# A change to a kernel

A Trainium2 kernel in raw Bass. Each change is traced through the code before it is run; then its result is given, and at the end why.

## The inputs

From the reference program:

~~~python
kernel_name = 'mk_metaformer_d2_conv_nhwc256_r4_c0e1d2'
~~~

The reference program's inputs, by name, type and shape:

~~~text
x: float32 [32, 16, 16, 64]
L0_conv_w1: float32 [3, 3, 64, 64]
L0_conv_b1: float32 [64]
L0_conv_w2: float32 [3, 3, 64, 64]
L0_conv_b2: float32 [64]
L0_ffn_router_w: float32 [8, 64]
L0_ffn_w1: float32 [8, 64, 64]
L0_ffn_b1: float32 [8, 64]
L0_ffn_w2: float32 [8, 64, 64]
L0_ffn_b2: float32 [8, 64]
L1_conv_Wd: float32 [8, 64, 64]
L1_conv_Wc: float32 [64, 512]
L1_conv_bc: float32 [64]
L1_ffn_Wr: float32 [64, 8]
L1_ffn_br: float32 [8]
L1_ffn_W1: float32 [8, 64, 64]
L1_ffn_b1: float32 [8, 64]
L1_ffn_g1: float32 [8, 64]
L1_ffn_be1: float32 [8, 64]
L1_ffn_m1: float32 [8, 64]
L1_ffn_v1: float32 [8, 64]
L1_ffn_W2: float32 [8, 64, 64]
L1_ffn_b2: float32 [8, 64]
L1_ffn_g2: float32 [8, 64]
L1_ffn_be2: float32 [8, 64]
L1_ffn_m2: float32 [8, 64]
L1_ffn_v2: float32 [8, 64]
L1_ffn_Wo: float32 [8, 64, 64]
L1_ffn_bo: float32 [8, 64]
~~~

## The kernel

This version passes the check below. Parts that the changes do not touch are left out, as marked.

~~~python
from contextlib import ExitStack
import concourse.bass as bass
from concourse import mybir
ALU = mybir.AluOpType
ACT = mybir.ActivationFunctionType
AX = mybir.AxisListType
F32 = mybir.dt.float32
F32R = mybir.dt.float32r
P = 128
B, H, W, C = 32, 16, 16, 64
E = 8
T = 4
NP = B // 2
KP = E // 2
CH = P * T
NB = NP // 2
T2 = 2 * T
# ... lines 18 to 21 left out
LAG = 4
NM = NB + LAG
# ... lines 24 to 28 left out
ROW = {name: KP * n for n, name in enumerate(VECS)}
ROW_GB1 = KP * len(VECS)
# ... lines 31 to 34 left out
def wait(eng, sem, value):
    if isinstance(value, int) and value <= 0:
        return
    eng.wait_ge(sem, value)
# ... lines 39 to 42 left out
def metaformer_kernel(nc, a, out):
    ctx = ExitStack()
    with ctx:
        def sb(name, shape, dt=F32):
            return ctx.enter_context(nc.sbuf_tensor(name, shape, dt))
# ... lines 48 to 51 left out
        bank = [ctx.enter_context(nc.psum_tensor(f"bank{i}", [P, 512], F32)) for i in range(8)]
# ... lines 53 to 55 left out
        xs_ffn = sb("xs_ffn", [P, NB, T2 * P], F32R)
# ... lines 57 to 61 left out
        sel_f = sb("sel_f", [P, KP, P])
        sel = sb("sel", [P, KP, P], F32R)
        rank = sb("rank", [P, E])
        neg_half = sb("neg_half", [P, 16])
        pos_half = sb("pos_half", [P, 16])
        eps_vec = sb("eps_vec", [P, 2 * T2])
# ... lines 68 to 74 left out
        w2 = sb("w2", [P, KP, C])
# ... lines 76 to 84 left out
        f2 = sb("f2", [P, KP, P])
        fo = sb("fo", [P, KP, C])
# ... lines 87 to 89 left out
        bn1 = sb("bn1", [P, 2, KP])
        bn2 = sb("bn2", [P, 3, KP])
        bn_t = sb("bn_t", [P, 4, KP])
        stats = sb("stats", [P, 16, 6])
        mv2 = sb("mv", [P, 2, 16, 2])
        mv = mv2[:, 0]
        veps = sb("veps", [P, 16])
        rstd = sb("rstd", [P, 16])
# ... lines 98 to 103 left out
        rtrace = sb("rtrace", [P, NP])
        trm = sb("trm", [P, NP])
        root = sb("root", [P, NP])
        Ac = sb("Ac", [P, NP, C])
        YZ = sb("YZ", [P, NP, 2, C])
        Zd = sb("Zd", [P, NP, P])
        Td = sb("Td", [P, NP, P])
        u_sum = sb("u_sum", [P, NP])
        u_own = sb("u_own", [P, NP, 2])
        z_own = sb("z_own", [P, NP, 2])
        yv = sb("yv", [C, 4, NP, 2])
        g1 = sb("g1", [C, NP * 2])
        g2 = sb("g2", [C, NP, 2])
        gsig = sb("gsig", [P, NP])
        gspread = sb("gspread", [P, NP, C])
        xc = sb("xc", [P, T2, C])
        xnb = sb("xnb", [P, 2, T2, C])
        hl = sb("hl", [P, T2, 2, C], F32R)
        xs = sb("xs", [P, 2, T2 * P], F32R)
        cs = sb("cs", [P, T2 * P], F32R)
        act = sb("act", [P, 2, CH])
        scaled = sb("scaled", [P, 2, CH])
        yTs = sb("yTs", [P, 2, 2 * P])
        lg = sb("lg", [P, T2, E])
        tmp = sb("tmp", [P, T2, E])
        one1 = sb("one1", [P, T2, E])
        one2 = sb("one2", [P, T2, E])
        m12 = sb("m12", [P, 8, T2])
        cw = sb("cw", [P, T2, E])
# ... lines 133 to 138 stand in the diff
        fsum = sb("fsum", [P, T2, C])
        feat = Td[:, 8:10, :].rearrange("p i (u c) -> p (i u) c", u=2)
        featT = Td[0:C, 0:4, :].rearrange("p i n -> p (i n)")
        fl = sb("fl", [P, 4, T, E])
        fm = sb("fm", [P, 4, T])
        whl = sb("whl", [P, T, 2, E], F32R)
        wT = sb("wT", [2 * E, T * P], F32R)
        wspread = YZ[:, :, :, :].rearrange("p (k i) t c -> p k (i t c)", k=KP)
        b2sel = sb("b2sel", [P, KP, 2, E])
        u16 = sb("u16", [2 * E, C])
        ctab = sb("ctab", [P, T * C])
        S = sem
        x_in = [S(f"x_in{g}") for g in range(NG)]
        w_gate, w_moe, w_conv, w_ffn, w_vec = S("w_gate"), S("w_moe"), S("w_conv"), S("w_ffn"), S("w_vec")
        consts, consts_v, zeroed = S("consts"), S("consts_v"), S("zeroed")
        vecs_ready, cols_ready = S("vecs_ready"), S("cols_ready")
        w_hi, w_lo, f2_scaled, b2_sel, diag_zero = (S(n) for n in ("w_hi", "w_lo", "f2_scaled", "b2_sel", "diag_zero"))
        bn_step, bn_pow, s2_spread = S("bn_step"), S("bn_pow"), S("s2_spread")
        conv_wT, conv_wTs, conv_v, conv_vs = S("conv_wT"), S("conv_wTs"), S("conv_v"), S("conv_vs")
        a_stats, a_mv, a_veps, a_rstd, a_xc, a_xn = (S(n) for n in ("a_stats", "a_mv", "a_veps", "a_rstd", "a_xc", "a_xn"))
        a_rsum, a_rmean, a_xcc, a_sq, a_xT, a_xTs, a_gram = (S(n) for n in ("a_rsum", "a_rmean", "a_xcc", "a_sq", "a_xT", "a_xTs", "a_gram"))
        a_trace, a_rtr, a_trm, a_root, a_A, a_Z0, a_Zd, a_P0, a_Y0 = (S(n) for n in ("a_trace", "a_rtr", "a_trm", "a_root", "a_A", "a_Z0", "a_Zd", "a_P0", "a_Y0"))
        n_P, n_T, n_YZ, n_C, n_Z = (S(n) for n in ("n_P", "n_T", "n_YZ", "n_C", "n_Z"))
        a_us, a_u, a_zu, a_zus, a_w, a_yi, a_y = (S(n) for n in ("a_us", "a_u", "a_zu", "a_zus", "a_w", "a_yi", "a_y"))
        g_c1, g_r1, g_c2, g_s, g_sp, g_G, g_done = (S(n) for n in ("g_c1", "g_r1", "g_c2", "g_s", "g_sp", "g_G", "g_done"))
        m_gx, m_x1, m_st, m_mv, m_ve, m_rs, m_xc, m_xn, m_hi, m_lo, m_xr = (S("m_" + n) for n in ("gx", "x1", "st", "mv", "ve", "rs", "xc", "xn", "hi", "lo", "xr"))
        m_X, m_xs, m_L, m_route, m_C, m_cs, m_cb, m_z, m_act, m_sc, m_l2, m_y, m_yT, m_yo, m_res = (
            S("m_" + n) for n in ("X", "xs", "L", "route", "C", "cs", "cb", "z", "act", "sc", "l2", "y", "yT", "yo", "res"))
        c_st, c_mv, c_ve, c_rs, c_xc, c_xn, c_hi, c_lo, c_X, c_xp, c_cv, c_cvs, c_bk, c_r2 = (
            S("c_" + n) for n in ("st", "mv", "ve", "rs", "xc", "xn", "hi", "lo", "X", "xp", "cv", "cvs", "bk", "r2"))
# ... lines 169 to 174 stand in the diff
        a_sqj, m_tanh, m_chl, m_gx0 = S("a_sqj"), S("m_tanh"), S("m_chl"), S("m_gx0")
        x_dram = a["x"].rearrange("b h w c -> (b h w c)").rearrange("(i p n) -> p i n", p=P, n=T * C)
        o_dram = out.rearrange("b h w c -> (b h w c)").rearrange("(i p n) -> p i n", p=P, n=T * C)
        def blk(t, b):
            return t[:, bass.ds(2 * b, 2), :].rearrange("p i (t c) -> p (i t) c", c=C)
        def slots(g):
            return slice(0 if g < NB else T2, T2 if g < LAG else 2 * T2)
        STEPS = 2 * ROUNDS
        def ns_group(n):
            return 2 * (n // STEPS) + n % 2
        def ns_last(n):
            return n % STEPS >= STEPS - 2
        def z_moves(n):
            return sum(not ns_last(m) for m in range(n))
        GRAM_BANK, Y0_BANK = (0, 1, 6, 6), (2, 3, 6, 6)
        HP = NP // 2
        COL_ZU, COL_W, COL_C1, COL_C2 = 0, 2 * NP, 4 * NP, 6 * NP
        COL_VECS = 8 * NP
        def halves(j):
            return slice(C * j, C * (j + 1))
        def on_diag(t, gr, j):
            return t[halves(j), GP * gr:GP * (gr + 1), halves(j)]
        block = ctx.enter_context(nc.Block())
        @block.sync
        def _(sp):
            for g in range(NG):
                sp.dma_start(x[:, GP * g:GP * (g + 1), :], x_dram[:, GP * g:GP * (g + 1), :]).then_inc(x_in[g], 16)
            sp.dma_start(gw1[:, :], a["L0_conv_w1"][1, 1]).then_inc(w_gate, 16)
            sp.dma_start(gw2[:, :], a["L0_conv_w2"][1, 1]).then_inc(w_gate, 16)
            sp.wait_ge(zeroed, 3)
            for name in VECS:
                sp.dma_start(vec_rows[ROW[name]:ROW[name] + KP, :],
# ... lines 207 to 220 left out
            for half in range(2):
# ... lines 222 to 224 left out
                sp.dma_start(fo[s, :, :], a["L1_ffn_Wo"].rearrange("(k two) h c -> two h k c", two=2)[half]).then_inc(w_ffn, 16)
            for part in range(2):
                sp.dma_start(bo[E * part:E * (part + 1), :], a["L1_ffn_bo"]).then_inc(w_ffn, 16)
# ... lines 228 to 236 left out
        def _(pool):
            g = nc.gpsimd
            g.memset(neg_half[:, :], -0.5).then_inc(consts, 1)
            g.memset(pos_half[:, :], 0.5).then_inc(consts, 1)
            g.memset(eps_vec[:, 0:T2], EPS_C).then_inc(consts, 1)
            g.memset(eps_vec[:, T2:2 * T2], EPS_T).then_inc(consts, 1)
# ... lines 243 to 268 left out
            for base in (0, -E):
                pool.wait_ge(consts, n)
                fill(sel_f[:, :, :].rearrange("p k (u h) -> p k u h", u=2), 1.0, base, [[-2, KP], [-1, 2], [0, C]]).then_inc(consts, 1)
                n += 1
            pool.wait_ge(zeroed, 3)
            def tok_rstd(gr):
                pool.wait_ge(a_mv, gr + 1)
                wait(pool, a_rstd, gr)
                g.tensor_scalar(veps[:, :], mv2[:, gr % 2, :, 1], EPS_C, None, ALU.add).then_inc(a_veps, 1)
                pool.wait_ge(a_veps, gr + 1)
                wait(pool, a_xn, gr)
                g.tensor_tensor(rstd[:, :], veps[:, :], neg_half[:, :], ALU.pow).then_inc(a_rstd, 1)
            def centre_rows(gr):
# ... lines 282 to 284 left out
                g.tensor_tensor(xcc[gr % 2][:, :, :], xn[:, GP * gr:GP * (gr + 1), :],
                                rep(rmean[:, gr % 2, :].rearrange("p (n o) -> p n o", o=1), 2, M), ALU.subtract).then_inc(a_xcc, 1)
# ... lines 287 to 295 left out
            g.tensor_tensor(root[:, :], trm[:, :], pos_half[:, :], ALU.pow).then_inc(a_root, 1)
# ... lines 297 to 301 left out
            col = lambda name: cols[:, ROW[name]:ROW[name] + KP]
            for i, n in enumerate("12"):
                g.tensor_scalar(bn_t[:, 2 * i, :], col("L1_ffn_v" + n), EPS_BN, None, ALU.add).then_inc(bn_step, 1)
            for i in range(2):
                pool.wait_ge(bn_step, i + 1)
                g.tensor_tensor(bn_t[:, 2 * i + 1, :], bn_t[:, 2 * i, :], neg_half[:, 0:KP], ALU.pow).then_inc(bn_pow, 1)
            for i, (n, bn) in enumerate((("1", bn1), ("2", bn2))):
                pool.wait_ge(bn_pow, i + 1)
                k = 2 + 4 * i
                g.tensor_tensor(bn[:, 0, :], bn_t[:, 2 * i + 1, :], col("L1_ffn_g" + n), ALU.mult).then_inc(bn_step, 1)
                g.tensor_tensor(bn_t[:, 2 * i, :], col("L1_ffn_b" + n), col("L1_ffn_m" + n), ALU.subtract).then_inc(bn_step, 1)
                pool.wait_ge(bn_step, k + 2)
                g.tensor_tensor(bn_t[:, 2 * i + 1, :], bn_t[:, 2 * i, :], bn[:, 0, :], ALU.mult).then_inc(bn_step, 1)
# ... lines 315 to 317 left out
            g.tensor_scalar(bn2[:, 2, :], bn2[:, 1, :], -1.0, None, ALU.mult).then_inc(bn_step, 1)
            for i, (lo, src, high) in enumerate(((router[:, 1, :], cols[:, ROW_ROUTER:NROWS], router[:, 0, :]),
# ... lines 320 to 322 left out
                g.tensor_tensor(lo, src, high.bitcast(F32), ALU.subtract).then_inc(w_lo, 1)
            def moe_x1(b):
# ... lines 325 to 327 left out
                gx = blk(xn, b).rearrange("p (i t) c -> p i t c", t=T)
                gb = rep(gate[:, 2 * b:2 * b + 2, :].rearrange("p i (o c) -> p i o c", o=1), 2, T)
                g.tensor_tensor(gx, gx, gb, ALU.mult).then_inc(m_gx, 1)
                pool.wait_ge(m_gx, b)
                g.tensor_tensor(blk(x, b), blk(x, b), blk(xn, b), ALU.add).then_inc(m_x1, 1)
            def moe_rstd(b):
                if b >= NB:
                    return
                pool.wait_ge(m_mv, b + 1)
                wait(pool, m_rs, b)
                g.tensor_scalar(veps[:, 0:T2], mv[:, 0:T2, 1], EPS_T, None, ALU.add).then_inc(m_ve, 1)
                pool.wait_ge(m_ve, b + 1)
                wait(pool, m_xn, b)
                g.tensor_tensor(rstd[:, 0:T2], veps[:, 0:T2], neg_half[:, 0:T2], ALU.pow).then_inc(m_rs, 1)
            def moe_sub(b):
                if b >= NB:
                    return
                pool.wait_ge(m_xn, b)
                g.tensor_tensor(xc[:, :, :], blk(x, b), rep(mv[:, 0:T2, 0].rearrange("p (n o) -> p n o", o=1), 2, C),
                                ALU.subtract).then_inc(m_xc, 1)
            def moe_mult(b):
# ... lines 349 to 352 left out
                pool.wait_ge(m_hi, b - 1)
                pool.wait_ge(m_lo, b - 1)
                pool.wait_ge(m_xr, b - 1)
                g.tensor_tensor(xnb[:, b % 2], xc[:, :, :], rep(rstd[:, 0:T2].rearrange("p (n o) -> p n o", o=1), 2, C),
                                ALU.mult).then_inc(m_xn, 1)
            def moe_low(b):
                if b >= NB:
                    return
                pool.wait_ge(m_hi, b + 1)
                g.tensor_tensor(hl[:, :, 1, :], xnb[:, b % 2], hl[:, :, 0, :].bitcast(F32), ALU.subtract).then_inc(m_lo, 1)
                g.tensor_tensor(blk(x, b), blk(x, b), xnb[:, b % 2], ALU.add).then_inc(m_xr, 1)
            moe_x1(1)
            moe_rstd(0)
            moe_low(0)
            moe_rstd(1)
            moe_x1(2)
            moe_low(1)
            moe_rstd(2)
            moe_mult(2)
            moe_x1(3)
            for b in range(NB):
                moe_x1(b + 4)
                moe_low(b + 2)
                moe_rstd(b + 3)
                moe_sub(b + 3)
                moe_mult(b + 3)
            def mix_rstd(g_):
                sl = slots(g_)
                pool.wait_ge(c_mv, g_ + 1)
# ... lines 382 to 406 stand in the diff
            with g.Fori(0, NB) as b:
                g.tensor_tensor(x[:, bass.ds(2 * b, 2), :], x[:, bass.ds(2 * b, 2), :], ct, ALU.add).then_inc(r_add, 1)
        @block.vector
        def _(dve):
            v = nc.vector
            def token_stats(b, src, n, s_st, s_mv, free=None):
                for t in range(n):
                    last = v.bn_stats(stats[:, t, :], src(t))
                last.then_inc(s_st, 1)
                dve.wait_ge(s_st, b + 1)
                for t in range(n):
                    last = v.bn_aggr(mv[:, t, :], stats[:, t, :])
                last.then_inc(s_mv, 1)
            def over(col, n, c=C):
                return rep(col.rearrange("p (n o) -> p n o", o=1), 2, c)
            v.memset(Zd[:, :, :], 0.0).then_inc(diag_zero, 1)
            v.memset(Td[:, :, :], 0.0).then_inc(diag_zero, 1)
            v.memset(z_own[:, :, :], 0.0).then_inc(diag_zero, 1)
            v.memset(b2sel[:, :, :, :], 0.0).then_inc(diag_zero, 1)
            def tok_stats(gr):
                dve.wait_ge(x_in[gr], 16)
                xg = x[:, GP * gr:GP * (gr + 1), :].rearrange("p i (t c) -> p (i t) c", c=C)
                wait(dve, a_mv, gr)
                for t in range(16):
                    last = v.bn_stats(stats[:, t, :], xg[:, t, :])
                last.then_inc(a_stats, 1)
                dve.wait_ge(a_stats, gr + 1)
                wait(dve, a_veps, gr - 1)
                wait(dve, a_xc, gr - 1)
                for t in range(16):
                    last = v.bn_aggr(mv2[:, gr % 2, t, :], stats[:, t, :])
                last.then_inc(a_mv, 1)
            def tok_sub(gr):
# ... lines 440 to 442 left out
                v.tensor_tensor(ng, xg, over(mv2[:, gr % 2, :, 0], 16), ALU.subtract).then_inc(a_xc, 1)
            def tok_mult(gr):
# ... lines 445 to 447 left out
                v.tensor_tensor(ng, ng, over(rstd[:, :], 16), ALU.mult).then_inc(a_xn, 1)
# ... lines 449 to 453 left out
                v.tensor_scalar(rmean[:, gr % 2, :], rsum[:, :], 1.0 / M, None, ALU.mult).then_inc(a_rmean, 1)
            def cov(gr):
# ... lines 456 to 458 left out
                v.tensor_scalar(trm[:, gs], bank[7][:, gs], 1.0 / M, None, ALU.mult).then_inc(a_trm if gr == NG - 1 else a_rtr, 1)
                dve.wait_ge(a_rtr, 2 * gr + 1)
                dve.wait_ge(a_gram, gr + 1)
                for j in range(2):
                    gram = bank[GRAM_BANK[gr]][halves(j), :].rearrange("p (i n) -> p i n", n=P)[:, :, halves(j)]
                    last = v.tensor_tensor(Ac[halves(j), gs, :], gram, over(rtrace[halves(j), gs], GP), ALU.mult)
                last.then_inc(a_A, 1)
                dve.wait_ge(a_A, gr + 1)
                v.scalar_tensor_tensor(out=YZ[:, gs, 1, :], in0=Ac[:, gs, :], scalar=-0.5, in1=rep(two_ident15[:, :].rearrange("p (o n) -> p o n", o=1), 1, GP),
                                       op0=ALU.mult, op1=ALU.add).then_inc(a_Z0, 1)
# ... lines 469 to 474 left out
            def row_sums(gr):
# ... lines 476 to 480 left out
                v.tensor_tensor(u_own[:, gs, :], over(u_sum[:, gs], GP, 2), own, ALU.mult).then_inc(a_u, 1)
            def moe_stat(b, t):
                if b >= NB:
                    return
                if t == 0:
                    wait(dve, m_x1, b)
                    wait(dve, m_mv, b)
                v.bn_stats(stats[:, t, :], blk(x, b)[:, t, :]).then_inc(m_st, 1)
            def moe_aggr(b):
                dve.wait_ge(m_st, T2 * (b + 1))
                wait(dve, m_ve, b)
                wait(dve, m_xc, b)
                for t in range(T2):
                    last = v.bn_aggr(mv[:, t, :], stats[:, t, :])
                last.then_inc(m_mv, 1)
            def moe_stats(b):
                for t in range(T2):
                    moe_stat(b, t)
                moe_aggr(b)
            def moe_sub(b):
                dve.wait_ge(m_mv, b + 1)
                wait(dve, m_xn, b)
                v.tensor_tensor(xc[:, :, :], blk(x, b), over(mv[:, 0:T2, 0], T2), ALU.subtract).then_inc(m_xc, 1)
            def moe_mult(b):
# ... lines 505 to 510 left out
                v.tensor_tensor(xnb[:, u], xc[:, :, :], over(rstd[:, 0:T2], T2), ALU.mult).then_inc(m_xn, 1)
            ROUTE = 19
            def route(b, part):
                base = ROUTE * b
                mx = lambda i: m12[:, i, :]
                rk = rep(rank[:, :].rearrange("p (o e) -> p o e", o=1), 1, T2)
                TT = v.tensor_tensor
                def largest(values, m, onehot, n, slot=None):
# ... lines 519 to 522 left out
                    TT(onehot, values, over(mx(m), T2, E), ALU.is_equal).then_inc(m_route, 1)
                def first_of(onehot, n, slot):
                    dve.wait_ge(m_route, base + n)
                    TT(onehot, onehot, rk, ALU.mult).then_inc(m_route, 1)
# ... lines 527 to 533 left out
                    TT(onehot, onehot, over(mx(7), T2, E), ALU.is_equal).then_inc(m_route, 1)
                if part == 0:
# ... lines 536 to 541 left out
                if part == 1:
                    first_of(one1[:, :, :], 4, 0)
                if part == 2:
                    dve.wait_ge(m_route, base + 7)
                    v.scalar_tensor_tensor(out=tmp[:, :, :], in0=one1[:, :, :], scalar=-3.0e38, in1=lg[:, :, :],
                                           op0=ALU.mult, op1=ALU.add).then_inc(m_route, 1)
# ... lines 548 to 551 left out
                if part == 3:
                    TT(mx(2), mx(1), mx(0), ALU.subtract).then_inc(m_route, 1)
                    first_of(one2[:, :, :], 11, 4)
                if part == 4:
                    dve.wait_ge(m_tanh, b + 1)
                    v.tensor_scalar(mx(4), mx(3), 0.5, 0.5, ALU.mult, ALU.add).then_inc(m_route, 1)
                    v.tensor_scalar(mx(5), mx(3), -0.5, 0.5, ALU.mult, ALU.add).then_inc(m_route, 1)
                    dve.wait_ge(m_route, base + 16)
                    TT(one1[:, :, :], one1[:, :, :], over(mx(5), T2, E), ALU.mult).then_inc(m_route, 1)
                    TT(one2[:, :, :], one2[:, :, :], over(mx(4), T2, E), ALU.mult).then_inc(m_route, 1)
                    if b:
                        moe_stat(b + 2, 6)
                    dve.wait_ge(m_route, base + 18)
                    wait(dve, m_chl, 2 * b)
                    TT(cw[:, :, :], one1[:, :, :], one2[:, :, :], ALU.add).then_inc(m_route, 1)
                    dve.wait_ge(m_route, base + 19)
                    wait(dve, m_C, 2 * b)
                    v.tensor_copy(chl[:, :, 0, :], cw[:, :, :]).then_inc(m_chl, 1)
                    if b:
                        moe_stat(b + 2, 7)
                    dve.wait_ge(m_chl, 2 * b + 1)
                    v.tensor_tensor(chl[:, :, 1, :], cw[:, :, :], chl[:, :, 0, :].bitcast(F32), ALU.subtract).then_inc(m_chl, 1)
            def moe_add(b, q):
                dve.wait_ge(m_yo, 2 * b + q + 1)
                dve.wait_ge(m_xr, b + 1)
                i = 2 * b + q
                v.tensor_tensor(x[:, i, :], x[:, i, :], bank[4 + q][:, 2 * P:4 * P], ALU.add).then_inc(m_res, 1)
            def moe_scale(b, n):
                N = 8 * b + n
                dve.wait_ge(m_cb, N + 1)
                dve.wait_ge(m_act, N + 1)
                wait(dve, m_l2, N - 1)
                v.tensor_tensor(scaled[:, n % 2, :], act[:, n % 2, :], bank[2 + n % 2][:, :], ALU.mult).then_inc(m_sc, 1)
            def mix_parts(g_):
                parts = []
                if g_ < NB:
                    parts.append((g_, 0))
# ... lines 589 to 614 stand in the diff
                for b, s0 in mix_parts(g_):
                    last = v.tensor_tensor(xcn[:, s0:s0 + T2], blk(x, b), over(mv[:, s0:s0 + T2, 0], T2), ALU.subtract)
                last.then_inc(c_xc, 1)
            def mix_mult(g_):
                sl = slots(g_)
                dve.wait_ge(c_xc, g_ + 1)
                dve.wait_ge(c_rs, g_ + 1)
# ... lines 622 to 628 stand in the diff
                v.tensor_tensor(x[:, i, :], x[:, i, :], bank[4 + q][:, 0:T * C], ALU.add).then_inc(c_r2, 1)
            def ns_t(n):
                gr = ns_group(n)
                dve.wait_ge(n_P, n + 1)
                for j in range(2):
                    p = bank[gr % 2][halves(j), 0:GP * C].rearrange("p (i c) -> p i c", c=C)
                    i15 = rep(two_ident15[halves(j), :].rearrange("p (o n) -> p o n", o=1), 1, GP)
                    last = v.scalar_tensor_tensor(out=on_diag(Td, gr, j), in0=p, scalar=-0.5, in1=i15, op0=ALU.mult, op1=ALU.add)
                last.then_inc(n_T, 1)
            def y_terms(h):
                hs = slice(HP * h, HP * (h + 1))
                dve.wait_ge(a_us, 2 * h + 2)
                for j in range(2):
                    v.tensor_scalar(yv[:, 1, hs, j], u_sum[halves(j), hs], 1.5 / C, None, ALU.mult).then_inc(a_yi, 1)
                dve.wait_ge(a_root, 1)
                for j in range(2):
                    v.tensor_copy(yv[:, 0, hs, j], root[halves(j), hs]).then_inc(a_yi, 1)
            def z_columns(h):
                hs = slice(HP * h, HP * (h + 1))
                dve.wait_ge(a_zu, h + 1)
                for j in range(2):
                    c0 = COL_ZU + 2 * HP * h + j
                    v.tensor_copy(z_own[halves(j), hs, j], bank[4][0:C, c0:c0 + 2 * HP - 1:2]).then_inc(a_zus, 1)
            def y_final(h):
                cs_ = slice(2 * HP * h, 2 * HP * (h + 1))
                yf = yv[:, :, :, :].rearrange("p k i j -> p k (i j)")
                dve.wait_ge(a_w, h + 1)
                dve.wait_ge(a_yi, 4 * h + 4)
                v.scalar_tensor_tensor(out=yf[:, 2, cs_], in0=bank[4][0:C, COL_W + 2 * HP * h:COL_W + 2 * HP * (h + 1)],
                                       scalar=-0.5 / C, in1=yf[:, 1, cs_], op0=ALU.mult, op1=ALU.add).then_inc(a_y, 1)
                dve.wait_ge(a_y, 2 * h + 1)
                v.tensor_tensor(yf[:, 3, cs_], yf[:, 2, cs_], yf[:, 0, cs_], ALU.mult).then_inc(a_y, 1)
            def gate_rows(h):
                hs = slice(HP * h, HP * (h + 1))
                dve.wait_ge(g_s, h + 1)
                for j in range(2):
                    v.tensor_scalar(gsig[halves(j), hs], g2[:, hs, j], 0.5, 0.5, ALU.mult, ALU.add).then_inc(g_sp, 1)
                dve.wait_ge(g_sp, 3 * h + 2)
                v.tensor_tensor(gspread[:, hs, :], over(gsig[:, hs], HP), rep(two_ident[:, :].rearrange("p (o c) -> p o c", o=1), 1, HP),
                                ALU.mult).then_inc(g_sp, 1)
# ... lines 669 to 698 left out
            v.tensor_scalar(half_gb2[:, :], cols[0:C, ROW_GB2:ROW_GB2 + 1], 0.5, None, ALU.mult).then_inc(cols_ready, 1)
# ... lines 700 to 716 left out
            for half in range(2):
                flat = b2sel[halves(half), :, :, :].rearrange("p k s e -> p (k s e)")
                step = 2 * E + 2
                for part in range(2):
                    first = E * part + half
                    v.tensor_copy(flat[:, first:first + (KP - 1) * step + 1:step], bn2[halves(half), 1, :]).then_inc(b2_sel, 1)
            dve.wait_ge(g_done, 1)
            gx = blk(xn, 0).rearrange("p (i t) c -> p i t c", t=T)
            gb = rep(gate[:, 0:2, :].rearrange("p i (o c) -> p i o c", o=1), 2, T)
            v.tensor_tensor(gx, gx, gb, ALU.mult).then_inc(m_gx0, 1)
            dve.wait_ge(m_gx0, 1)
            v.tensor_tensor(blk(x, 0), blk(x, 0), blk(xn, 0), ALU.add).then_inc(m_gx0, 1)
# ... lines 729 to 736 left out
            v.tensor_tensor(f2[:, :, :], f2[:, :, :], bank[6][:, :].rearrange("p (k n) -> p k n", n=P), ALU.mult).then_inc(f2_scaled, 1)
            dve.wait_ge(conv_vs, 1)
            v8 = bank[7][:, :].rearrange("p (d o) -> p d o", d=8)
            v.tensor_tensor(vconv[:, :, 1, :], v8, vconv[:, :, 0, :].bitcast(F32), ALU.subtract).then_inc(conv_vs, 1)
# ... lines 741 to 747 left out
            for part in range(5):
                route(0, part)
            moe_stats(2)
            moe_sub(2)
            for b in range(NB):
# ... lines 753 to 769 left out
                    moe_add(b - 1, 1)
                if more:
                    route(b + 1, 3)
                moe_scale(b, 5)
                if more:
                    route(b + 1, 4)
                moe_scale(b, 6)
                if more3:
                    moe_aggr(b + 3)
                moe_scale(b, 7)
                if b == NB - 2:
                    mix_stats(0)
                    mix_sub(0)
            b = NB - 1
            moe_scale(b, 0)
            moe_add(b - 1, 0)
            moe_scale(b, 1)
            mix_mult(0)
            moe_scale(b, 2)
            mix_stats(1)
            moe_scale(b, 3)
            moe_add(b - 1, 1)
            mix_sub(1)
            moe_scale(b, 4)
            mix_mult(1)
            moe_scale(b, 5)
            mix_stats(2)
            moe_scale(b, 6)
            mix_sub(2)
            moe_scale(b, 7)
# ... lines 800 to 813 stand in the diff
            rstep(R_FEAT, v.tensor_copy(feat[:, :, :].rearrange("p t c -> p (t c)"), bank[0][:, 0:T * C]))
            dve.wait_ge(r_pe, 3)
            rstep(R_FEATT, v.tensor_copy(featT[:, :], bank[1][0:C, :]))
            dve.wait_ge(r_log, 1)
            brb = rep(br[:, :].rearrange("p (o e) -> p o e", o=1), 1, T)
            rstep(R_LOG, v.tensor_tensor(fl[:, 0], bank[0][:, 0:T * E].rearrange("p (t e) -> p t e", t=T), brb, ALU.add))
            dve.wait_ge(r_dve, R_LOG)
            rstep(R_MAX, v.tensor_reduce(fm[:, 0, :], fl[:, 0], AX.X, ALU.max))
            dve.wait_ge(r_dve, R_MAX)
            rstep(R_SUB, v.tensor_tensor(fl[:, 1], fl[:, 0], over(fm[:, 0, :], T, E), ALU.subtract))
            dve.wait_ge(r_act, 1)
            rstep(R_SUM, v.tensor_reduce(fm[:, 1, :], fl[:, 2], AX.X, ALU.add))
            dve.wait_ge(r_dve, R_SUM)
            rstep(R_REC, v.reciprocal(fm[:, 2, :], fm[:, 1, :]))
            dve.wait_ge(r_dve, R_REC)
            rstep(R_W, v.tensor_tensor(fl[:, 3], fl[:, 2], over(fm[:, 2, :], T, E), ALU.mult))
            dve.wait_ge(r_dve, R_W)
            rstep(R_WH, v.tensor_copy(whl[:, :, 0, :], fl[:, 3]))
            dve.wait_ge(r_dve, R_WH)
            rstep(R_WL, v.tensor_tensor(whl[:, :, 1, :], fl[:, 3], whl[:, :, 0, :].bitcast(F32), ALU.subtract))
            rstep(R_U16, v.tensor_tensor(u16[:, :], bank[4][0:2 * E, 0:C], bo[:, :], ALU.add))
            dve.wait_ge(r_spread, 1)
            v.tensor_copy(wspread[:, 0, :], bank[0][:, :]).then_inc(r_ws, 1)
            def ffn_scale(b, n):
                k = n % KP
                dve.wait_ge(f_z2, 8 * b + n + 1)
                wait(dve, f_l3, 8 * b + n - 1)
                v.scalar_tensor_tensor(out=scaled[:, n % 2, :], in0=bank[2 + n % 2][:, :], scalar=bn2[:, 2, k:k + 1],
                                       in1=wspread[:, k, :], op0=ALU.max, op1=ALU.mult).then_inc(f_h2, 1)
            def ffn_add(b, q):
# ... lines 844 to 853 left out
            dve.wait_ge(r_pe, 5)
# ... lines 855 to 869 left out
        def _(act_e):
# ... lines 871 to 961 left out
            def evac_c(b, q):
                act_e.wait_ge(m_C, 2 * b + q + 1)
                wait(act_e, m_cb, 8 * (b - 1) + KP * (q + 1))
                wait(act_e, m_l2, 8 * (b - 1) + KP * q + 1)
                s.activation(cs[:, CH * q:CH * (q + 1)], bank[6 + q][:, :], ACT.Copy).then_inc(m_cs, 1)
            def evac_y(b, q):
                act_e.wait_ge(m_l2, KP * (2 * b + q + 1))
                wait(act_e, m_yo, 2 * b + q - 1)
                s.activation(yTs[:, q, :], bank[4 + q][:, 0:2 * P], ACT.Copy).then_inc(m_yT, 1)
            def gelu(b, n):
# ... lines 972 to 974 left out
                s.activation(act[:, n % 2, :], bank[n % 2][:, :], ACT.Gelu, bias=cols[:, n % KP:n % KP + 1]).then_inc(m_act, 1)
            def mix_high(g_):
                sl = slots(g_)
                act_e.wait_ge(c_xn, g_ + 1)
# ... lines 979 to 981 left out
                wait(act_e, d_X, 2 * (g_ - 1 - LAG))
                s.activation(hlc[:, g_ % 2, sl, 0, :], xnc[:, g_ % 2, sl], ACT.Copy).then_inc(c_hi, 1)
            def mix_pad(b, q):
# ... lines 985 to 987 left out
                src = bank[6 + q][:, :].rearrange("p (t i r w) -> p i r w t", t=T, i=2, r=H)
                for j in range(2):
                    dst = xp[:, 2 * q + j, 1:H + 1, 1:W + 1].rearrange("p r (w t) -> p r w t", t=T)
                    last = s.activation(dst, src[:, j], ACT.Copy)
# ... lines 992 to 1002 left out
            hi(0, 0, m_xn, m_hi, [])
# ... lines 1004 to 1007 left out
            hi(1, 1, m_xn, m_hi, [(m_X, 2)])
# ... lines 1009 to 1012 left out
            for b in range(NB):
# ... lines 1014 to 1023 left out
                if more2:
                    hi(b + 2, b % 2, m_xn, m_hi, [(m_X, 2 * b + 4)])
# ... lines 1026 to 1042 left out
            for b in range(NM - 1):
# ... lines 1044 to 1047 left out
                if b + 2 < NM:
# ... lines 1049 to 1053 left out
                if b + 1 >= LAG:
                    ffn_in(b + 1 - LAG, 0)
                    ffn_in(b + 1 - LAG, 1)
            def evac_f(b, q):
                act_e.wait_ge(f_l3, KP * (2 * b + q + 1))
                wait(act_e, f_yo, 2 * b + q - 1)
                s.activation(yTs[:, q, :], bank[4 + q][:, 0:2 * P], ACT.Copy).then_inc(f_yT, 1)
            def first_relu(b, n):
                k = n % KP
# ... lines 1063 to 1066 left out
            s.activation(fm[:, 3, :], neg_half[:, 0:T], ACT.Exp).then_inc(r_warm, 1)
# ... lines 1068 to 1072 left out
            act_e.wait_ge(r_pe, 4)
# ... lines 1074 to 1090 left out
        def _(pe):
# ... lines 1092 to 1218 left out
            for k in range(KP):
# ... lines 1220 to 1245 left out
                                       chl[:, T * q + j, :, :].rearrange("p s e -> p (s e)").bitcast(F32), ident[:, :])
                last.then_inc(m_C, 1)
            def moe_first(b, n):
                N, q, k = 8 * b + n, n // KP, n % KP
                wait(pe, m_sc, N - 1)
                pe.wait_ge(m_cs, 2 * b + q + 1)
                t.matmul(bank[2 + n % 2][:, :], sel[:, k, :], cs[:, CH * q:CH * (q + 1)], start=True, stop=True).then_inc(m_cb, 1)
                wait(pe, m_act, N - 1)
                for part in range(2):
                    last = t.matmul(bank[n % 2][:, :], w1s[:, part, P * k:P * (k + 1)], xs[:, b % 2, CH * q:CH * (q + 1)],
                                    start=(part == 0), stop=(part == 1))
                last.then_inc(m_z, 1)
            def moe_second(b, n):
                N, q, k = 8 * b + n, n // KP, n % KP
                if k == 0:
                    wait(pe, m_yT, 2 * b + q - 1)
                    wait(pe, m_res, 2 * b + q - 1)
                    for half in range(2):
                        t.matmul(bank[4 + q][C * half:C * (half + 1), 0:2 * P], b2rows[:, :],
                                 cs[:, CH * q + 2 * P * half:CH * q + 2 * P * (half + 1)].bitcast(F32), start=True, stop=False)
                pe.wait_ge(m_sc, N + 1)
                for half in range(2):
                    last = t.matmul(bank[4 + q][C * half:C * (half + 1), 0:2 * P], w2[:, k, :],
                                    scaled[:, n % 2, 2 * P * half:2 * P * (half + 1)], start=False, stop=(k == KP - 1))
                last.then_inc(m_l2, 1)
            def back(yt, s_yT, s_yo, b, q):
                pe.wait_ge(s_yT, 2 * b + q + 1)
                o = bank[4 + q][:, 2 * P:4 * P].rearrange("p (h j c) -> p j h c", h=2, j=2)
                for j in range(2):
# ... lines 1275 to 1281 stand in the diff
                    wait(pe, d_xs, 2 * (g_ - LAG) + q - 1)
                for j in range(T):
                    last = t.transpose(bank[(2 if part else 6) + q][:, P * j:P * (j + 1)],
                                       hlc[:, g_ % 2, T2 * part + T * q + j, :, :].rearrange("p s c -> p (s c)").bitcast(F32), ident[:, :])
                last.then_inc(d_X if part else c_X, 1)
            def mix_conv(b, q):
                i = 2 * b + q
                pe.wait_ge(c_xp, i + 1)
                wait(pe, c_cvs, i - 1)
                for d, (dx, dy) in enumerate(DIRECTIONS):
                    src = xp[:, 2 * q:2 * q + 2, 1 - dy:1 - dy + H, 1 - dx:1 - dx + W]
                    last = t.matmul(bank[q][:, :], vconv[:, d, :, :].rearrange("p s c -> p (s c)"), src,
                                    start=(d == 0), stop=(d == 7))
                last.then_inc(c_cv, 1)
            def mix_back(b, q):
                i = 2 * b + q
                pe.wait_ge(c_cvs, i + 1)
                wait(pe, c_r2, i - 1)
                if b == 0:
                    pe.wait_ge(m_res, 2 * NB)
                for j in range(T):
                    last = t.matmul(bank[4 + q][:, C * j:C * (j + 1)], cvs[:, q, j:CH:T], two_ident[:, :], start=True, stop=True)
                last.then_inc(c_bk, 1)
            gate_conv1(1)
            pe.wait_ge(f2_scaled, 1)
            moe_x(0, 0)
            pe.wait_ge(conv_vs, 2)
            moe_x(0, 1)
            gate_conv2(1)
            pe.wait_ge(w_lo, 3)
# ... lines 1312 to 1332 left out
                    if n == 1 and more:
                        moe_logits(b + 1, 0)
                        moe_logits(b + 1, 1)
                    if n == 3 and b:
                        back(yTs, m_yT, m_yo, b - 1, 1)
                    if n == 7 and not more:
                        pe.wait_ge(m_cs, 2 * NB)
                        mix_x(0, 0, 0)
                        mix_x(0, 0, 1)
                if more:
                    moe_c(b + 1, 0)
                    moe_c(b + 1, 1)
                back(yTs, m_yT, m_yo, b, 0)
            moe_second(NB - 1, 6)
            moe_second(NB - 1, 7)
            back(yTs, m_yT, m_yo, NB - 1, 1)
            pe.wait_ge(m_act, 8 * NB)
            pe.wait_ge(m_sc, 8 * NB)
            for b in range(NM - 1):
                if 0 <= b < NB:
                    mix_conv(b, 0)
                if b + 1 < NB:
                    mix_x(b + 1, 0, 0)
                    mix_x(b + 1, 0, 1)
                if 0 <= b < NB:
                    mix_conv(b, 1)
                    mix_back(b, 0)
                if b + 1 >= LAG:
                    mix_x(b + 1, 1, 0)
# ... lines 1362 to 1367 stand in the diff
                if n == 0:
                    pe.wait_ge(d_xs, 2 * b + 2)
                src = xs_ffn[:, bass.ds(b, 1), CH * q:CH * (q + 1)].rearrange("p o n -> p (o n)")
                for part in range(2):
                    last = t.matmul(bank[6 + n % 2][:, :], f1s[:, part, P * k:P * (k + 1)], src,
                                    start=(part == 0), stop=(part == 1))
                last.then_inc(f_z1, 1)
            def ffn2(b, n):
                k = n % KP
                pe.wait_ge(f_h1, 8 * b + n + 1)
                wait(pe, f_h2, 8 * b + n - 1)
                t.matmul(bank[2 + n % 2][:, :], f2[:, k, :], act[:, n % 2, :], start=True, stop=True).then_inc(f_z2, 1)
            def ffn3(b, n):
                q, k = (n // KP) % 2, n % KP
                if k == 0:
                    wait(pe, f_yT, 2 * b + q - 1)
                    wait(pe, f_res, 2 * b + q - 1)
                pe.wait_ge(f_h2, 8 * b + n + 1)
                for half in range(2):
# ... lines 1387 to 1406 stand in the diff
                last = t.transpose(bank[1][0:C, P * j:P * (j + 1)], feat[:, j, :], ident[:, :])
            last.then_inc(r_pe, 1)
            pe.wait_ge(r_dve, R_FEATT)
            for j in range(T):
                last = t.matmul(bank[0][:, E * j:E * (j + 1)], featT[:, P * j:P * (j + 1)], wr[:, :], start=True, stop=True)
            last.then_inc(r_log, 1)
            pe.wait_ge(d_xs, 2 * NB)
            pe.wait_ge(f2_scaled, 1)
            ffn2(0, 0)
            ffn2(0, 1)
            pe.wait_ge(r_dve, R_WL)
            for j in range(T):
                last = t.transpose(bank[1][0:2 * E, P * j:P * (j + 1)], whl[:, j, :, :].rearrange("p s e -> p (s e)").bitcast(F32), ident[:, :])
            last.then_inc(r_pe, 1)
            pe.wait_ge(r_act, 2)
            for k in range(KP):
                if k == 2:
                    pe.wait_ge(r_dve, R_U16)
                    for j in range(T):
                        last = t.matmul(bank[5][:, C * j:C * (j + 1)], wT[:, P * j:P * (j + 1)].bitcast(F32), u16[:, :], start=True, stop=True)
                    last.then_inc(r_pe, 1)
                    pe.wait_ge(r_ws, 1)
                if k == 3:
                    pe.wait_ge(r_wa, 1)
                t.matmul(bank[k % 2][:, :], sel[0:2 * E, k, :], wT[:, :], start=True, stop=True).then_inc(r_spread, 1)
            for n in range(2, 8):
                ffn1(0, n)
                if n >= 3:
                    ffn2(0, n - 1)
                if n - 2 == KP:
# ... lines 1437 to 1439 left out
            with t.Fori(1, NB) as b:
                for n in range(8):
                    ffn1(b, n)
# ... lines 1443 to 1475 left out
~~~

## The check

Each version is built for the chip and then run in the instruction-level simulator with its race detector on. The run must end, and the outputs must be finite and agree with the reference within bounds. A version can fail by a data race, a semaphore race, a deadlock, NaN or inf, wrong values, a read of memory that it has not written, or a refusal by the build. The simulator fills memory that was never written with NaN and refuses most reads of bytes that still belong to an earlier tile. The race detector takes semaphore waits and drains, with what follows from them, as order. Queue order serves between TensorE's matmuls and transposes, except in the row-tile case below; on another engine it does not order a compute instruction's write after an earlier compute instruction's read, whatever the distance. It also counts as data races, when nothing orders them, two engines on one PSUM bank and 32-partition quadrant, reads included; two matmuls from different row tiles of one tiling mode into one bank and quadrant; and two Pool instructions in which different Q7 cores both read or both write the same 16 partitions, the cores being counted from each operand's start partition. A wait on an engine's compute instruction covers its earlier compute instructions. Most reads of SBUF or PSUM bytes last written under another tensor's name are refused, padding included.

## Change 1, to the kernel above

~~~diff
--- before.py
+++ after.py
@@ -133,6 +133,7 @@
         chl = sb("chl", [P, T2, P // E, E], F32R)
         xp = sb("xp", [P, 4, PADH, PADW], F32R)
         cvs = sb("cvs", [P, 2, CH])
+        rstdc = sb("rstdc", [P, 2, 2 * T2])
         xcn = Zd[:, 0:NP // 2, :].rearrange("p i (u c) -> p (i u) c", c=C)
         xnc = YZ[:, :, :, :].rearrange("p (v i) t c -> p v (i t) c", v=2)
         hlc = xn[:, :, :].bitcast(F32R).rearrange("p (v i) (t s c) -> p v (i t) s c", v=2, t=2, s=2)
@@ -169,6 +170,7 @@
         d_X, d_xs, d_acc = S("d_X"), S("d_xs"), S("d_acc")
         r_log = S("r_log")
         r_pe, r_dve, r_act, r_add = S("r_pe"), S("r_dve"), S("r_act"), S("r_add")
+        c_lo_last = S("c_lo_last")
         r_spread, r_ws, r_wa, r_warm = S("r_spread"), S("r_ws"), S("r_wa"), S("r_warm")
         f_z1, f_h1, f_z2, f_h2, f_l3, f_y, f_yT, f_yo, f_res = (S("f_" + n) for n in ("z1", "h1", "z2", "h2", "l3", "y", "yT", "yo", "res"))
         stored = S("stored")
@@ -382,25 +384,26 @@
                 wait(pool, c_rs, g_)
                 if g_ == 0:
                     pool.wait_ge(m_rs, NB)
-                    pool.wait_ge(m_xn, NB)
                 g.tensor_tensor(veps[:, sl], mv[:, sl, 1], eps_vec[:, sl], ALU.add).then_inc(c_ve, 1)
                 pool.wait_ge(c_ve, g_ + 1)
-                wait(pool, c_xn, g_)
-                g.tensor_tensor(rstd[:, sl], veps[:, sl], neg_half[:, sl], ALU.pow).then_inc(c_rs, 1)
+                wait(pool, c_xn, g_ - 1)
+                g.tensor_tensor(rstdc[:, g_ % 2, sl], veps[:, sl], neg_half[:, sl], ALU.pow).then_inc(c_rs, 1)
             def mix_low(g_):
                 sl = slots(g_)
                 pool.wait_ge(c_hi, g_ + 1)
                 g.tensor_tensor(hlc[:, g_ % 2, sl, 1, :], xnc[:, g_ % 2, sl], hlc[:, g_ % 2, sl, 0, :].bitcast(F32),
                                 ALU.subtract).then_inc(c_lo, 1)
             mix_rstd(0)
+            mix_low(0)
             mix_rstd(1)
-            mix_low(0)
             for g_ in range(2, NM + 1):
                 if g_ < NM:
                     mix_rstd(g_)
-                mix_low(g_ - 1)
+                if g_ - 1 < NM - 1:
+                    mix_low(g_ - 1)
                 if g_ - 1 >= LAG:
                     wait(pool, d_acc, g_ - 1 - LAG)
+                    pool.wait_ge(c_xn, g_)
                     g.tensor_tensor(fsum[:, :, :], fsum[:, :, :], xnc[:, (g_ - 1) % 2, T2:2 * T2], ALU.add).then_inc(d_acc, 1)
             pool.wait_ge(r_dve, R_CTAB)
             ct = rep(ctab[:, :].rearrange("p (o n) -> p o n", o=1), 1, 2)
@@ -589,26 +592,34 @@
                 if g_ >= LAG:
                     parts.append((g_ - LAG, T2))
                 return parts
-            def mix_stats(g_):
+            def mix_stat(g_, part):
+                b, s0 = (g_ - LAG, T2) if part else (g_, 0)
+                if not 0 <= b < NB:
+                    return
+                wait(dve, c_mv, g_)
+                if g_ == 0:
+                    dve.wait_ge(m_mv, NB)
+                if part:
+                    dve.wait_ge(c_r2, 2 * b + 2)
+                else:
+                    dve.wait_ge(m_res, 2 * b + 2)
+                for t in range(T2):
+                    last = v.bn_stats(stats[:, s0 + t, :], blk(x, b)[:, t, :])
+                last.then_inc(c_st, 1)
+            def mix_aggr(g_):
+                dve.wait_ge(c_st, min(g_ + 1, NB) + max(g_ + 1 - LAG, 0))
                 if g_ == 0:
                     dve.wait_ge(m_ve, NB)
                     dve.wait_ge(m_xc, NB)
                 wait(dve, c_ve, g_)
-                if g_ < NB:
-                    dve.wait_ge(m_res, 2 * g_ + 2)
-                if g_ >= LAG:
-                    dve.wait_ge(c_r2, 2 * (g_ - LAG) + 2)
-                for b, s0 in mix_parts(g_):
-                    src = blk(x, b)
-                    for t in range(T2):
-                        last = v.bn_stats(stats[:, s0 + t, :], src[:, t, :])
-                last.then_inc(c_st, 1)
-                dve.wait_ge(c_st, g_ + 1)
                 wait(dve, c_xc, g_)
                 for b, s0 in mix_parts(g_):
                     for t in range(T2):
                         last = v.bn_aggr(mv[:, s0 + t, :], stats[:, s0 + t, :])
                 last.then_inc(c_mv, 1)
+            def mix_stats(g_):
+                mix_stat(g_, 0)
+                mix_aggr(g_)
             def mix_sub(g_):
                 dve.wait_ge(c_mv, g_ + 1)
                 wait(dve, c_xn, g_)
@@ -622,7 +633,7 @@
                 wait(dve, c_lo, g_ - 1)
                 wait(dve, c_hi, g_ - 1)
                 wait(dve, d_acc, g_ - 1 - LAG)
-                v.tensor_tensor(xnc[:, g_ % 2, sl], xcn[:, sl], over(rstd[:, sl], sl.stop - sl.start), ALU.mult).then_inc(c_xn, 1)
+                v.tensor_tensor(xnc[:, g_ % 2, sl], xcn[:, sl], over(rstdc[:, g_ % 2, sl], sl.stop - sl.start), ALU.mult).then_inc(c_xn, 1)
             def mix_add(b, q):
                 i = 2 * b + q
                 dve.wait_ge(c_bk, i + 1)
@@ -800,14 +811,19 @@
             moe_add(b, 0)
             moe_add(b, 1)
             for b in range(NM - 2):
+                mix_stat(b + 3, 0)
+                if 1 <= b <= NB:
+                    mix_add(b - 1, 0)
+                    mix_add(b - 1, 1)
+                mix_stat(b + 3, 1)
                 if b + 3 < NM:
-                    mix_stats(b + 3)
+                    mix_aggr(b + 3)
                 mix_mult(b + 2)
                 if b + 3 < NM:
                     mix_sub(b + 3)
-                if 0 <= b < NB:
-                    mix_add(b, 0)
-                    mix_add(b, 1)
+            dve.wait_ge(c_hi, NM)
+            sl, u = slots(NM - 1), (NM - 1) % 2
+            v.tensor_tensor(hlc[:, u, sl, 1, :], xnc[:, u, sl], hlc[:, u, sl, 0, :].bitcast(F32), ALU.subtract).then_inc(c_lo_last, 1)
             def rstep(n, ins):
                 ins.then_inc(r_dve, 1)
             dve.wait_ge(r_pe, 2)
@@ -1275,7 +1291,10 @@
                     last = t.transpose(o[:, j], yt[:, q, P * j:P * (j + 1)], ident[:, :])
                 last.then_inc(s_yo, 1)
             def mix_x(g_, part, q):
-                pe.wait_ge(c_lo, g_ + 1)
+                if g_ == NM - 1:
+                    pe.wait_ge(c_lo_last, 1)
+                else:
+                    pe.wait_ge(c_lo, g_ + 1)
                 if part == 0:
                     wait(pe, c_xp, 2 * g_ + q - 1)
                 else:
@@ -1362,6 +1381,13 @@
                     mix_x(b + 1, 1, 1)
                 if 0 <= b < NB:
                     mix_back(b, 1)
+                if b == NB:
+                    pe.wait_ge(b2_sel, 4)
+                    pe.wait_ge(c_r2, 2 * NB)
+                    for k in range(KP):
+                        last = t.matmul(bank[4][0:2 * E, 0:C], b2sel[:, k, :, :].rearrange("p s e -> p (s e)"), fo[:, k, :],
+                                        start=(k == 0), stop=(k == KP - 1))
+                    last.then_inc(r_pe, 1)
             def ffn1(b, n):
                 q, k = n // KP, n % KP
                 wait(pe, f_h1, 8 * b + n - 1)
@@ -1387,20 +1413,14 @@
                     last = t.matmul(bank[4 + q][C * half:C * (half + 1), 0:2 * P], fo[:, k, :],
                                     scaled[:, n % 2, 2 * P * half:2 * P * (half + 1)], start=(k == 0), stop=(k == KP - 1))
                 last.then_inc(f_l3, 1)
-            pe.wait_ge(b2_sel, 4)
-            pe.wait_ge(c_r2, 2 * NB)
-            for k in range(KP):
-                last = t.matmul(bank[4][0:2 * E, 0:C], b2sel[:, k, :, :].rearrange("p s e -> p (s e)"), fo[:, k, :],
-                                start=(k == 0), stop=(k == KP - 1))
-            last.then_inc(r_pe, 1)
             pe.wait_ge(c_cvs, 2 * NB)
             pe.wait_ge(c_xp, 2 * NB)
-            ffn1(0, 0)
             pe.wait_ge(d_acc, NB)
             for q in range(2):
                 last = t.matmul(bank[0][:, 0:T * C], half_mean[:, :], fsum[:, T * q:T * (q + 1), :].rearrange("p t c -> p (t c)"),
                                 start=(q == 0), stop=(q == 1))
             last.then_inc(r_pe, 1)
+            ffn1(0, 0)
             ffn1(0, 1)
             pe.wait_ge(r_dve, R_FEAT)
             for j in range(T):
~~~

### Trace

**Step 1. Hunks in order.**
- Adds `rstdc` [P, 2, 16] (128 B per partition).
- Adds semaphore `c_lo_last`.
- Pool `mix_rstd`: drops `m_xn >= NB`, writes `rstdc[:, g_ % 2, sl]`, and waits `c_xn >= g_-1` instead of `g_`.
- Pool order: `mix_low(0)` goes before `mix_rstd(1)`; `mix_low(11)` is dropped; the `fsum` add gains `c_xn >= g_`.
- DVE: `mix_stats` is split into `mix_stat(g_, part)` and `mix_aggr(g_)`, with a new `c_st` count.
- `mix_mult` reads `rstdc`.
- DVE loop: `mix_add(b-1)` sits between the two stat parts; a last subtract writes `hlc` and signals `c_lo_last`.
- PE `mix_x`: group 11 waits on `c_lo_last`.
- PE: the `b2sel` matmuls into bank 4 move into the loop at b == 8; `ffn1(0, 0)` moves behind the `fsum` matmuls.

Constants: NB = 8, LAG = 4, NM = 12, T2 = 8, KP = 4.

**Step 2. `rstdc`.** Who writes it before the first read? `mix_rstd(0)` writes slots 0:8 of half 0. `mix_mult(0)` waits `c_rs >= 1` and reads the same slots. At g=4 both use 0:16, at g=11 both use 8:16. Write after read: `mix_rstd(2)` overwrites what `mix_mult(0)` read and waits `c_xn >= 1`, which is that read. At g=11 it waits 10, which is `mix_mult(9)`. The distance of two matches the two halves. `veps` is rewritten only after `c_rs >= g_`, the previous pow, or `m_rs >= NB` at g=0. Dropping `m_xn >= NB` guarded the old `rstd`, which these groups no longer write. The operands are fp32 SBUF on Pool and DVE, which is legal.

**Step 3. `mix_low(0)` without `m_xn`.** `hlc` lies over `xn`, which Pool read in `moe_x1(7)`. Is the Pool write ordered after it? `mix_low(0)` waits `c_hi >= 1`, ACT waited `c_xn >= 1`, and DVE came through `moe_stat(7, 0)` with `m_x1`, which that read precedes. Ordered.

**Step 4. Counting `c_st`.** Part 0 runs for g=0..7, part 1 for g=4..11. After g=2 the count is 3, and `mix_aggr(2)` waits min(3,8)+0 = 3. After g=4 it is 5+1 = 6, wait 6. After g=7: 8+4 = 12, wait 12. After g=11: 8+8 = 16, wait 16. At loop b=9, `mix_stat(12, 0)` has block 12 and `mix_stat(12, 1)` block 8; both return. All increments come from one engine in order.

**Step 5. `stats` and `mv` reuse.** `stats` slots are rewritten after `c_mv >= g_`, the previous aggregate; at g=0 `m_mv >= 8` covers `moe_aggr(7)`. `mv` is rewritten in `mix_aggr` after `c_ve >= g_`, `c_xc >= g_`, and at g=0 `m_ve`, `m_xc` at 8. Both closed.

**Step 6. `x` and the moved adds.** Loop b=1: `mix_stat(4, 0)`, `mix_add(0, 0)`, `mix_add(0, 1)`, then `mix_stat(4, 1)` waits `c_r2 >= 2`, just supplied. Loop b=8: `mix_add(7, *)`, then `mix_stat(11, 1)` waits 16. `mix_add` writes x after older reads by the stats and `mix_sub`. The wait `c_bk >= i+1` follows from PE's conv, `c_xp`, `c_X`, `c_lo` and `c_xn`, so `c_xc` of that block precedes it.

**Step 7. Cycle in the steady loop?** DVE loop b now blocks on `c_bk` of block b-1 before `mix_mult(b+2)`. PE reaches `mix_back(b-1, 1)` after `mix_x(b, *, *)`, needing `c_lo >= b+1`. Pool gives that after `mix_rstd(b+1)`, which needs `c_mv >= b+2` (DVE loop b-2), and `c_hi >= b+1`, whose `c_xn` also came in loop b-2. PE `mix_back(b, 0)` waits `c_r2 >= 2b-1`, from loop b, itself needing only `c_bk` of b-1. No printed cycle; ACT's exact order in lines 1044 to 1053 is left out.

**Step 8. Start-up cycle?** `mix_rstd(1)` now stands behind `mix_low(0)`, which needs `mix_high(0)` on ACT. DVE does `mix_mult(0)` after `moe_scale(7, 1)`, but `mix_mult(1)` after `moe_scale(7, 4)`, and that needs `c_rs >= 2`. If ACT placed `mix_high(0)` behind `gelu(7, 7)`, then PE's `moe_first(7, 7)` would wait on `moe_scale(7, 5)`, which follows `mix_mult(1)`: a cycle. Where `mix_high(0)` stands falls in lines 1026 to 1042, left out. `mix_mult(0)` being placed as early as scale 1 makes an early `mix_high(0)` natural, yet nothing printed fixes it. Open.

**Step 9. `mix_low` and `fsum` ends.** At g_=11 Pool does `mix_low(10)`, making `c_lo` 11, what `mix_x(10, 1, q)` asks. At g_=12 it skips `mix_low(11)`, waits `d_acc >= 7` and `c_xn >= 12`, then adds half 1, slots 8:16. `d_acc` ends at 8. At g_=5 it waits `d_acc >= 0` and `c_xn >= 5`. `mix_mult(11)` wants `c_lo >= 10`, `c_hi >= 10`, `d_acc >= 6`, all reachable before it.

**Step 10. The DVE subtract.** It writes `hlc[:, 1, 8:16, 1]`. Its `xnc` input came from the same queue, and the Trainium skill's VectorE page says a same-engine read after write needs a semaphore. `c_hi >= 12` is reached only after ACT saw `c_xn >= 12`, so it is ordered. The old contents, group 9, were read by `mix_x(9, 1, q)`; `mix_high(11)` waits `d_X >= 2*(11-1-4)` = 12, exactly those two `mix_x` calls after groups 4..8. That also orders Pool's `mix_low(9)` write, through PE's `c_lo >= 10`. PE group 11 waits `c_lo_last >= 1`.

**Step 11. `wspread` over `xnc`.** The last readers of YZ are this subtract and the `fsum` add. PE passed `c_lo_last` and `d_acc >= 8` before any `r_spread`, so a writer waiting on `r_spread` comes later. Closed for the printed k=0 writer.

**Step 12. Bank 4 on PE.** The matmuls at b=8 write bank 4 rows 0:16. `c_r2 >= 16` covers every `mix_add` read, and `mix_back(7, 1)` ran at b=7. DVE loop 8 supplies the 16 without anything from PE loop 9. Later trips write banks 2 and 3 only. `r_pe` still numbers 1 for these and 2 for `fsum`, matching the DVE's `r_pe >= 2`. The loading of `fo` has its wait outside the printed lines; no removed line carried one.

**Step 13. `ffn1(0, 0)` later.** It writes bank 6 after `c_xp >= 16`. Between, `fsum` goes to bank 0 after `c_cvs >= 16`. `d_acc` reaches 8 through Pool and `c_xn` only, with no `f_z1` in that chain, so nothing is starved.

**Step 14. Weighing.** No printed line yields a race or wrong count. The riskiest new access is the DVE write into `hlc` for group 11, closed by `dve.wait_ge(c_hi, NM)` with `wait(act_e, d_X, 2 * (g_ - 1 - LAG))`. What remains is the start-up order of step 8; if the forecast is wrong, a deadlock is the likeliest form. The forecast is a pass.

Verdict before the run: it passes the check (chance of passing: 82 in 100).

### Result

The version passed the check.

## Why change 1 passed

A near version failed with a data race:

~~~text
RaceCondition: Single-core race (core 0)
READ(YZ) without proper synchronization with prior op WRITE(YZ) which is DVE instruction #929, but this READ is only synchronized with DVE instructions through #927.
Prior Instruction I-2137 : DVE TensorTensor wait:S[d_acc]>=6 out=[dt.float32@YZ_set+1536:[[2048, 128], [1, 512]]] in=[dt.float32@Zd_set+512:[[2048, 128], [1, 512]], dt.float32@rstdc_set+24:[[32, 128], [1, 8], [0, 64]]] op=AluOpType.mult  update:S[c_xn]++1
[cut]
~~~

From that version to this one:

~~~diff
--- before.py
+++ after.py
@@ -404,4 +404,5 @@
                 if g_ - 1 >= LAG:
                     wait(pool, d_acc, g_ - 1 - LAG)
+                    pool.wait_ge(c_xn, g_)
                     g.tensor_tensor(fsum[:, :, :], fsum[:, :, :], xnc[:, (g_ - 1) % 2, T2:2 * T2], ALU.add).then_inc(d_acc, 1)
             pool.wait_ge(r_dve, R_CTAB)
~~~

The change drops `mix_low` for group 11 from Pool. In earlier trips `mix_low(g_ - 1)` waits `c_hi >= g_`. ACT's `mix_high` gives that count only after `c_xn >= g_`, so the wait also ordered the following `fsum` add behind `mix_mult`. At g_ = 12 the guard `if g_ - 1 < NM - 1:` is false. Pool then reads `xnc[:, 1, T2:2 * T2]` with only `d_acc >= 7` before it, and that is Pool's own count. Now `pool.wait_ge(c_xn, g_)` asks for 12, the increment of `mix_mult(11)`.

The near version differs only by that wait. The message names the writer: a DVE multiply with `S[d_acc]>=6` (11 - 1 - 4), output `YZ_set+1536` (half 1 at 1024, slot 8 at 512) and second input `rstdc_set+24` (16 + 8). This is `mix_mult(11)`. The reader is cut from the message. The `fsum` add at g_ = 12 is the one printed reader of that half left without an order behind `mix_mult(11)`, and the added wait stands directly before it. In the passing kernel before the change, the unconditional `mix_low(g_ - 1)` with `pool.wait_ge(c_hi, g_ + 1)` gave that order. The deciding rule, that only semaphore waits and drains, with what follows from them, order two engines here, comes from the check and the message. The Trainium skill's overview page agrees that engines synchronize only through semaphores.

On a chip. No chip run of this version is shown, and a pass in the simulator leaves that open.

The trace in hindsight. The forecast was right. Step 9 holds the deciding fact, `c_xn >= 12` before the last add, but never says that the dropped `mix_low(11)` had carried this order. Step 14 names the `hlc` write as riskiest instead.

Step 10's count holds: groups 4..8 give 10 and the two `mix_x` calls of group 9 make 12. Step 13, "through Pool and c_xn only", is false: the chain also uses `c_hi` in `mix_low`, and `c_lo` and `c_hi` in `mix_mult`.

Step 8 rested on left-out ACT lines; the pass settles that no start-up cycle exists in the simulator. Step 7 left ACT's order open and is settled likewise. Step 12 left the loading wait of `fo` unseen; the pass shows no race there.

To carry over. When a loop's last trip moves an instruction to another engine, list the waits that left with it and check that each later reader on the old engine still has an order behind its producer, here `c_hi` standing in for `c_xn`.
